# Re-laying the PSUM banks: one eight-bank tensor, q/k projection as two 64-row matmuls in banks 6 and 7, v / max-transpose / group statistics moved to bank 5

A Trainium2 kernel in raw Bass, reviewed for correctness before it was run.

## The reference

~~~python
import numpy as np
import jax
import jax.numpy as jnp
def _softmax(x, axis=-1):
    return jax.nn.softmax(x, axis=axis)
def _gelu(x):
    return jax.nn.gelu(x, approximate=True)
def _silu(x):
    return jax.nn.silu(x)
def _sigmoid(x):
    return jax.nn.sigmoid(x)
def _layernorm(x, axis=-1, eps=1e-05):
    m = jnp.mean(x, axis=axis, keepdims=True)
    v = jnp.var(x, axis=axis, keepdims=True)
    return (x - m) / jnp.sqrt(v + eps)
def _scatter_add(tgt, idx, src, axis=0):
    return tgt.at[idx].add(src)
def _segment_sum(src, seg, n):
    return jax.ops.segment_sum(src, seg, n)
kernel_name = 'mk_conv_seq_d2_conv_nchw256_r4_ece2c6'
def setup_inputs(seed: int=0):
    np.random.seed(seed)
    _w = jnp.asarray
    def _rec_inputs():
        import jax
        import jax.numpy as jnp
        _gk = jax.random.key(seed)
        x = -0.000125 + 0.9999 * jax.random.normal(jax.random.fold_in(_gk, 1), (32, 64, 16, 16), jnp.float32)
        return x
    x = _rec_inputs()
    def _L0_conv_setup():
        import jax, jax.numpy as jnp
        from jax import lax
        import numpy as np
        key = jax.random.key(seed)
        k1, k2, k3 = jax.random.split(key, 3)
        B, C, H, W = (32, 64, 16, 16)
        KC, KS = (5, 5)
        x = jax.random.normal(k1, (B, C, H, W), dtype=jnp.float32)
        w_c = jax.random.normal(k2, (1, 1, KC), dtype=jnp.float32) * 0.3
        w_s = jax.random.normal(k3, (1, 2, KS, KS), dtype=jnp.float32) * 0.2
        return {'x': x, 'w_c': w_c, 'w_s': w_s}
    _L0_conv_all = _L0_conv_setup()
    _L0_conv_in = {k: v for k, v in _L0_conv_all.items() if k in ('w_c', 'w_s')}
    del _L0_conv_all
    def _L1_conv_setup():
        import math
        import jax, jax.numpy as jnp
        import numpy as np
        CHANNELS = 64
        NUM_HEADS = 4
        GROUPS = 32
        EPS = 1e-05
        key = jax.random.key(seed)
        ks = jax.random.split(key, 7)
        b, c, h, w = (8, CHANNELS, 48, 48)
        return {'x': jax.random.normal(ks[0], (b, c, h, w), dtype=jnp.float32), 'gn_w': jax.random.uniform(ks[1], (c,), dtype=jnp.float32), 'gn_b': jax.random.normal(ks[2], (c,), dtype=jnp.float32) * 0.02, 'qkv_w': jax.random.normal(ks[3], (3 * c, c), dtype=jnp.float32) * (1.0 / math.sqrt(c)), 'qkv_b': jax.random.normal(ks[4], (3 * c,), dtype=jnp.float32) * 0.02, 'proj_w': jax.random.normal(ks[5], (c, c), dtype=jnp.float32) * (1.0 / math.sqrt(c)), 'proj_b': jax.random.normal(ks[6], (c,), dtype=jnp.float32) * 0.02}
    _L1_conv_all = _L1_conv_setup()
    _L1_conv_in = {k: v for k, v in _L1_conv_all.items() if k in ('gn_w', 'gn_b', 'qkv_w', 'qkv_b', 'proj_w', 'proj_b')}
    del _L1_conv_all
    return {'x': x, 'L0_conv_w_c': _L0_conv_in['w_c'], 'L0_conv_w_s': _L0_conv_in['w_s'], 'L1_conv_gn_w': _L1_conv_in['gn_w'], 'L1_conv_gn_b': _L1_conv_in['gn_b'], 'L1_conv_qkv_w': _L1_conv_in['qkv_w'], 'L1_conv_qkv_b': _L1_conv_in['qkv_b'], 'L1_conv_proj_w': _L1_conv_in['proj_w'], 'L1_conv_proj_b': _L1_conv_in['proj_b']}
def reference(x, L0_conv_w_c, L0_conv_w_s, L1_conv_gn_w, L1_conv_gn_b, L1_conv_qkv_w, L1_conv_qkv_b, L1_conv_proj_w, L1_conv_proj_b):
    import jax
    import jax.numpy as jnp
    def _L0_conv_ref(x, w_c, w_s):
        import jax, jax.numpy as jnp
        from jax import lax
        import numpy as np
        y = jnp.mean(x, axis=(2, 3))
        y = lax.conv_general_dilated(y[:, None, :], w_c, (1,), 'SAME')[:, 0, :]
        yc = jax.nn.sigmoid(x * y[:, :, None, None])
        avg_out = jnp.mean(yc, axis=1, keepdims=True)
        max_out = jnp.max(yc, axis=1, keepdims=True)
        sa_in = jnp.concatenate([avg_out, max_out], axis=1)
        sa = jax.nn.sigmoid(lax.conv_general_dilated(sa_in, w_s, (1, 1), 'SAME'))
        return yc * sa + x
    def _L1_conv_ref(x, gn_w, gn_b, qkv_w, qkv_b, proj_w, proj_b):
        import math
        import jax, jax.numpy as jnp
        import numpy as np
        CHANNELS = 64
        NUM_HEADS = 4
        GROUPS = 32
        EPS = 1e-05
        b, c, h, w = x.shape
        nh = NUM_HEADS
        hd = c // nh
        hw = h * w
        xg = x.reshape(b, GROUPS, c // GROUPS, h, w)
        mean = jnp.mean(xg, axis=(2, 3, 4), keepdims=True)
        var = jnp.mean(jnp.square(xg - mean), axis=(2, 3, 4), keepdims=True)
        xn = (xg - mean) * jax.lax.rsqrt(var + EPS)
        xn = xn.reshape(b, c, h, w) * gn_w[None, :, None, None] + gn_b[None, :, None, None]
        qkv = jnp.einsum('bchw,oc->bohw', xn, qkv_w) + qkv_b[None, :, None, None]
        q, k, v = jnp.split(qkv, 3, axis=1)
        q = q.reshape(b, nh, hd, hw)
        k = k.reshape(b, nh, hd, hw)
        v = v.reshape(b, nh, hd, hw)
        scale = 1.0 / math.sqrt(hd)
        attn = jnp.einsum('bndi,bndj->bnij', q, k) * scale
        attn = jax.nn.softmax(attn, axis=-1)
        out = jnp.einsum('bnij,bndj->bndi', attn, v)
        out = out.reshape(b, c, h, w)
        out = jnp.einsum('bchw,oc->bohw', out, proj_w) + proj_b[None, :, None, None]
        return x + out
    def _gn(v, G=32, eps=1e-05):
        B_, C_, H_, W_ = v.shape
        g = v.reshape(B_, G, C_ // G, H_, W_)
        m = jnp.mean(g, axis=(2, 3, 4), keepdims=True)
        s = jnp.var(g, axis=(2, 3, 4), keepdims=True)
        return ((g - m) / jnp.sqrt(s + eps)).reshape(v.shape)
    def _ln_c(v, eps=1e-06):
        m = jnp.mean(v, axis=1, keepdims=True)
        s = jnp.var(v, axis=1, keepdims=True)
        return (v - m) / jnp.sqrt(s + eps)
    def _ln_t(v, eps=1e-05):
        m = jnp.mean(v, axis=-1, keepdims=True)
        s = jnp.var(v, axis=-1, keepdims=True)
        return (v - m) / jnp.sqrt(s + eps)
    def _to_tokens(v):
        B_, C_, H_, W_ = v.shape
        return v.reshape(B_, C_, H_ * W_).transpose(0, 2, 1)
    def _from_tokens(t, like):
        B_, C_, H_, W_ = like.shape
        return t.transpose(0, 2, 1).reshape(B_, C_, H_, W_)
    x = _L0_conv_ref(x, L0_conv_w_c, L0_conv_w_s)
    x = _L1_conv_ref(x, L1_conv_gn_w, L1_conv_gn_b, L1_conv_qkv_w, L1_conv_qkv_b, L1_conv_proj_w, L1_conv_proj_b)
    return x
_drawn_inputs = setup_inputs
def setup_inputs(seed=0):
    import zlib
    import numpy as np
    out = dict(_drawn_inputs(seed))
    spreads = {}
    factors = {'L0_conv_w_c': 6.445,
     'L0_conv_w_s': 15.909,
     'L1_conv_gn_b': 2.963,
     'L1_conv_qkv_b': 3.23,
     'L1_conv_proj_b': 2.797}
    for name, (base, spread) in spreads.items():
        noise = np.random.default_rng([zlib.crc32(name.encode()), seed]).standard_normal(out[name].shape)
        drawn = base * np.exp(spread * noise) if base else spread * noise
        out[name] = jnp.asarray(drawn.astype(out[name].dtype))
    for name, factor in factors.items():
        out[name] = (out[name] * factor).astype(out[name].dtype)
    return out
~~~

## The kernel before

This version passed the check below.

~~~python
from contextlib import ExitStack
import concourse.bass as bass
from concourse import mybir
F32 = mybir.dt.float32
BF16 = mybir.dt.bfloat16
ALU = mybir.AluOpType
ACT = mybir.ActivationFunctionType
AX = mybir.AxisListType
P = 128
IMAGES, C, SIDE = 32, 64, 16
N = SIDE * SIDE
PAIRS = IMAGES // 2
HEADS, HD = 4, 16
TILES = N // P
KS = 5
GROUP = 4
GROUPS = PAIRS // GROUP
SLOTS = 6
KQ = SLOTS * HD
UNITS = 2 * HEADS
RING = 4
EARLY = (0, 1, GROUP)
EPS = 1e-5
LEAD = HEADS
SCALE = float(HD) ** -0.5
KPAD = SIDE * (SIDE + KS - 1)
C_DX, C_BAND = 0, KS * SIDE
PADC = C + KS - 1
C_IDENT = C_BAND + 2 * PADC
C_MEAN = C_IDENT + P
C_GROUP = C_MEAN + 2
C_END = C_GROUP + P
TSTRIDE = KPAD + P
def program(nc, x, w_rows, vecs, w_all, select, consts, out):
    ctx = ExitStack()
    with ctx:
        def sb(name, shape, dt=F32):
            return ctx.enter_context(nc.sbuf_tensor(name, shape, dt))
        def sem(name):
            return ctx.enter_context(nc.semaphore(name))
        bank = [ctx.enter_context(nc.psum_tensor(f"bank{i}", [P, 512], F32)) for i in range(8)]
        parts_dram = nc.dram_tensor("parts_dram", [RING, 3, 2, HD, HEADS * 2 * N], BF16).ap()
        gate_dram = nc.dram_tensor("gate_dram", [IMAGES, N], F32).ap()
        xall = sb("xall", [P, PAIRS, N])
        ycall = sb("ycall", [P, PAIRS, N])
        gate = sb("gate", [P, PAIRS, N])
        con = sb("con", [P, C_END])
        wall = sb("wall", [P, 448])
        vec = sb("vec", [P, 5])
        wrow = sb("wrow", [P, KS + 2 * KS * KS])
        ident = con[:, C_IDENT:C_IDENT + P]
        groupavg = con[:, C_GROUP:C_GROUP + P]
        identb = sb("identb", [P, P], BF16)
        ysum = sb("ysum", [P, PAIRS])
        tapprod = sb("tapprod", [P, KS, P])
        band = sb("band", [P, P])
        yscale = sb("yscale", [P, PAIRS])
        bandprod = sb("bandprod", [P, 2 * KS * SIDE * KS])
        bandrow = sb("bandrow", [P, TILES, 2, KS * SIDE])
        toep = sb("toep", [P, 2 * TILES * TSTRIDE])
        junk = sb("junk", [P, 1])
        maps = sb("maps", [P, TILES, 2, IMAGES])
        gate_s = sb("gate_s", [IMAGES, 2, N])
        sel = sb("sel", [2 * GROUP, 2 * P])
        warm = sb("warm", [P, 512], BF16)
        pbias = sb("pbias", [P, 1])
        bn6 = sb("bn6", [P, 6])
        mv = sb("mv", [P, 2])
        gmv = sb("gmv", [P, 2])
        sq = sb("sq", [P, 1])
        negvar = sb("negvar", [P, 1])
        vareps = sb("vareps", [P, 1])
        gna = sb("gna", [P, 1])
        gnb = sb("gnb", [P, 1])
        xn = sb("xn", [P, RING, N])
        z32 = sb("z32", [P, 2 * N])
        rest = sb("rest", [P, 2 * N])
        parts = sb("parts", [P, RING, 3, 2 * N], BF16)
        qs = sb("qs", [P, RING, HEADS, 2, N], BF16)
        ks = sb("ks", [P, RING, HEADS, 2, N], BF16)
        negmax = sb("negmax", [P, RING, P], BF16)
        maxrow = sb("maxrow", [16, RING, P], BF16)
        pt = sb("pt", [P, UNITS, TILES, N])
        vs = sb("vs", [P, RING, TILES, 2, HEADS, 2 * HD])
        rstd = sb("rstd", [P, 1])
        mhalf = sb("mhalf", [P, 1])
        eps = sb("eps", [P, 1])
        o_tok = sb("otok", [P, 2 * N // 32, 32])
        orec = sb("orec", [P, 2 * N // 32])
        onorm = sb("onorm", [P, 2 * N])
        yo = sb("yo", [P, RING, N])
        b_qk, b_v, b_p, w_gn, b_gn = (vec[:, i:i + 1] for i in range(5))
        w_qk = [wall[:, a * P:(a + 1) * P] for a in range(2)]
        w_v = wall[:, 256:384]
        w_p = wall[:, 384:448]
        yconv_bank, gate_bank = [bank[2], bank[6]], {0: bank[3], 1: bank[4], GROUP: bank[2]}
        s_bank = [bank[0], bank[1]]
        st_bank = [bank[2], bank[3]]
        o_bank = bank[4]
        z_bank = bank[5]
        v_psum = bank[6][:, 0:256]
        mt_psum = bank[6][:, 320:384].bitcast(BF16)
        y_psum = bank[7][:, 0:256]
        gs_psum = bank[6][:, 400:402]
        rows_in, con_in, ident_in, wall_in, vec_in, sel_in = sem("rows_in"), sem("con_in"), sem("ident_in"), sem("wall_in"), sem("vec_in"), sem("sel_in")
        x_in = [sem(f"x_in{g}") for g in range(GROUPS)]
        mhalf_ready, eps_ready = sem("mhalf_ready"), sem("eps_ready")
        identb_ready, fixed_ready = sem("identb_ready"), sem("fixed_ready")
        ysum_ready, yconv_ready, ys_ready = sem("ysum_ready"), sem("yconv_ready"), sem("ys_ready")
        yc_ready, yt_ready, maps_done = sem("yc_ready"), sem("yt_ready"), sem("maps_done")
        warm_ready, spread_ready, negmax_zero = sem("warm_ready"), sem("spread_ready"), sem("negmax_zero")
        prod_ready, band_ready, toep_zero, toep_in = sem("prod_ready"), sem("band_ready"), sem("toep_zero"), sem("toep_in")
        tapprod_ready, tap_ready, tables_ready = sem("tapprod_ready"), sem("tap_ready"), sem("tables_ready")
        sconv_ready, gate_ready = sem("sconv_ready"), sem("gate_ready")
        gate_out = [sem("gate_out0"), sem("gate_out1")]
        gate_in = [sem(f"gate_in{g}") for g in range(GROUPS)]
        pb_ready, pbias_ready = sem("pb_ready"), sem("pbias_ready")
        u_ready, x1_ready = sem("u_ready"), sem("x1_ready")
        gn_stat, gn_var, gn_shift = sem("gn_stat"), sem("gn_var"), sem("gn_shift")
        gs_ready, xn_ready = sem("gs_ready"), sem("xn_ready")
        z_ready, v_ready = sem("z_ready"), sem("v_ready")
        p1_ready, z32_ready = sem("p1_ready"), sem("z32_ready")
        split_step = sem("split_step")
        parts_out, stack_in = sem("parts_out"), [sem(f"stack_in{r}") for r in range(RING)]
        s_ready, max_done = sem("s_ready"), sem("max_done")
        mt_ready, mrow_ready, mrow_in = sem("mt_ready"), sem("mrow_ready"), sem("mrow_in")
        st_ready, exp_done = sem("st_ready"), sem("exp_done")
        vs_ready, pv_done = sem("vs_ready"), sem("pv_done")
        norm_step, y_ready = sem("norm_step"), sem("y_ready")
        sq_ready, negvar_ready, vareps_ready, rstd_ready, gn_scale = sem("sq_ready"), sem("negvar_ready"), sem("vareps_ready"), sem("rstd_ready"), sem("gn_scale")
        yo_ready, out_ready = sem("yo_ready"), sem("out_ready")
        stored = sem("stored")
        def wait(eng, semaphore, value):
            if not isinstance(value, int) or value > 0:
                eng.wait_ge(semaphore, value)
        def at(t, p):
            return t[:, p, :] if isinstance(p, int) else t[:, bass.ds(p, 1), :].rearrange("p a n -> p (a n)")
        AHEAD, BEHIND = 5, 2
        LOOP_FROM, LOOP_TO = 2, 10
        def stands_in(aside, k, u):
            if isinstance(k, int) and (k, u) in aside:
                aside[k, u]()
        def pipeline(eng, turn):
            def peeled(turns):
                for k in turns:
                    turn(k, lambda d, k=k: (k + d) % RING, lambda d, k=k: 0 <= k + d < PAIRS,
                         lambda d, k=k: (k + d) // RING + 1)
            peeled(range(-AHEAD, LOOP_FROM))
            with eng.Fori(0, (LOOP_TO - LOOP_FROM) // RING, 1) as laps:
                for j in range(LOOP_FROM, LOOP_FROM + RING):
                    turn(laps * RING + j, lambda d, j=j: (j + d) % RING, lambda d: True,
                         lambda d, j=j: laps + ((j + d) // RING + 1))
            peeled(range(LOOP_TO, PAIRS + BEHIND))
        def gate_write(eng, chunk, first, last):
            eng.wait_ge(gate_ready, chunk + 1)
            eng.dma_start(gate_dram[first:last, :], gate_s[0:last - first, chunk, :]).then_inc(gate_out[chunk], 16)
        def gate_read(eng, g):
            eng.wait_ge(gate_out[min(g, 1)], 16)
            for a in range(2):
                src = gate_dram[2 * g * GROUP:2 * (g + 1) * GROUP, :].rearrange("(q i) n -> i q n", i=2)[a]
                eng.dma_start(gate[C * a:C * (a + 1), g * GROUP:(g + 1) * GROUP, :],
                              src.unsqueeze(0).broadcast_to([C, GROUP, N])).then_inc(gate_in[g], 16)
        block = ctx.enter_context(nc.Block())
        @block.sync
        def _(sp):
            sp.dma_start(wrow[:, :], w_rows.partition_broadcast(P)).then_inc(rows_in, 16)
            sp.dma_start(con[:, 0:C_IDENT], consts[:, 0:C_IDENT]).then_inc(con_in, 16)
            for g in range(GROUPS):
                sp.dma_start(xall[:, g * GROUP:(g + 1) * GROUP, :],
                             x[2 * g * GROUP:2 * (g + 1) * GROUP].rearrange("(g i) c n -> (i c) g n", i=2)).then_inc(x_in[g], 16)
                if g == 0:
                    sp.dma_start(sel[:, :], select).then_inc(sel_in, 16)
                    sp.dma_start(con[:, C_IDENT:C_END], consts[:, C_IDENT:C_END]).then_inc(ident_in, 16)
            sp.wait_ge(toep_zero, 1)
            sp.wait_ge(band_ready, 2)
            for y in range(SIDE // TILES):
                r = slice(SIDE * y, SIDE * (y + 1))
                dst = toep[r, :].rearrange("p (a c) -> p a c", c=TSTRIDE)[:, :, y * SIDE:(y + KS) * SIDE]
                sp.dma_start(dst, bandrow[r, :, :, :].rearrange("p t m n -> p (t m) n")).then_inc(toep_in, 16)
            sp.dma_start(wall[:, :], w_all).then_inc(wall_in, 16)
            sp.dma_start(vec[:, :], vecs).then_inc(vec_in, 16)
            gate_write(sp, 0, 0, 2 * GROUP)
            gate_read(sp, 0)
            aside = {(-1, 1): lambda: gate_read(sp, 2), (0, 1): lambda: gate_read(sp, 3)}
            def turn(k, slot, has, lap):
                stands_in(aside, k, 0)
                if has(0):
                    wait(sp, mrow_ready, k + 1)
                    sp.dma_start(qs[KQ:KQ + 1, slot(0), :, :, :].rearrange("p h a (t n) -> p (h a t) n", t=TILES),
                                 maxrow[:, slot(0), :]).then_inc(mrow_in, 16)
                if has(2):
                    r = slot(2)
                    wait(sp, parts_out, 16 * (k + 3))
                    for first, q_parts, k_part in ((0, 3, 0), (3, 2, 1), (5, 1, 2)):
                        rows = slice(first * HD, (first + q_parts) * HD)
                        src_q = parts_dram[r, 0:q_parts, 0, :, :].rearrange("s d n -> d s n")
                        src_k = parts_dram[r, k_part, 1, :, :].unsqueeze(1).broadcast_to([HD, q_parts, HEADS * 2 * N])
                        sp.dma_start(qs[rows, r, :, :, :].rearrange("p h a n -> p (h a n)"), src_q).then_inc(stack_in[r], 16)
                        sp.dma_start(ks[rows, r, :, :, :].rearrange("p h a n -> p (h a n)"), src_k).then_inc(stack_in[r], 16)
                stands_in(aside, k, 1)
                if has(3):
                    r = slot(3)
                    wait(sp, split_step, 3 * (k + 4))
                    sp.dma_start(parts_dram[r].rearrange("s g d (h n) -> (g d h) s n", h=HEADS), parts[:, r, :, :]).then_inc(parts_out, 16)
                if has(-2):
                    wait(sp, out_ready, k - 1)
                    if isinstance(k, int):
                        dst = out[2 * (k - 2):2 * (k - 1)].rearrange("i c n -> (i c) n")
                    else:
                        dst = out[bass.ds(2 * (k - 2), 2)].rearrange("i c n -> (i c) n")
                    sp.dma_start(dst, at(xall, k - 2)).then_inc(stored, 16)
            pipeline(sp, turn)
            sp.wait_ge(stored, 16 * PAIRS)
        @block.gpsimd
        def _(pool):
            nc.gpsimd.memset(eps[:, :], EPS).then_inc(eps_ready, 1)
            nc.gpsimd.memset(mhalf[:, :], -0.5).then_inc(mhalf_ready, 1)
            nc.gpsimd.memset(warm[:, :], 0.0).then_inc(warm_ready, 1)
            nc.gpsimd.memset(negmax[:, :, :], 0.0).then_inc(negmax_zero, 1)
            nc.gpsimd.memset(toep[:, :], 0.0).then_inc(toep_zero, 1)
            pool.wait_ge(mhalf_ready, 1)
            pool.wait_ge(eps_ready, 1)
            pool.wait_ge(rows_in, 16)
            pool.wait_ge(con_in, 16)
            for d in range(KS):
                diagonal = con[:, C_BAND:C_IDENT].rearrange("p (i c) -> p i c", i=2)[:, :, d:d + C]
                nc.gpsimd.tensor_tensor(tapprod[:, d, :].rearrange("p (i c) -> p i c", i=2), diagonal,
                                        wrow[:, d:d + 1].unsqueeze(2).broadcast_to([P, 2, C]), ALU.mult).then_inc(tapprod_ready, 1)
            nc.gpsimd.memset(vs[:, :, :, :, :, :].rearrange("p r t a h d -> p (r t a h) d")[:, :, HD:2 * HD], 1.0).then_inc(fixed_ready, 1)
            pool.wait_ge(fixed_ready, 1)
            nc.gpsimd.memset(ks[KQ:KQ + 1, :, :, :, :], 1.0).then_inc(fixed_ready, 1)
            pool.wait_ge(fixed_ready, 2)
            pool.wait_ge(vec_in, 16)
            def turn(k, slot, has, lap):
                if has(5) and not (isinstance(k, int) and k + 5 in EARLY):
                    if isinstance(k, int) and k + 4 in EARLY:
                        pool.wait_ge(x1_ready, k + 5)
                    for g in [(k + 5) // GROUP] if isinstance(k, int) else range(1, GROUPS):
                        pool.wait_ge(gate_in[g], 32)
                    nc.gpsimd.tensor_tensor(at(ycall, k + 5), at(ycall, k + 5), at(gate, k + 5), ALU.mult).then_inc(u_ready, 1)
                    pool.wait_ge(u_ready, k + 6)
                    nc.gpsimd.tensor_tensor(at(xall, k + 5), at(ycall, k + 5), at(xall, k + 5), ALU.add).then_inc(x1_ready, 1)
                if has(4):
                    wait(pool, gn_var, k + 5)
                    nc.gpsimd.tensor_tensor(sq[:, :], gmv[:, 0:1], gmv[:, 0:1], ALU.mult).then_inc(sq_ready, 1)
                    wait(pool, sq_ready, k + 5)
                    nc.gpsimd.tensor_tensor(negvar[:, :], sq[:, :], gmv[:, 1:2], ALU.add).then_inc(negvar_ready, 1)
                    wait(pool, negvar_ready, k + 5)
                    nc.gpsimd.tensor_tensor(vareps[:, :], eps[:, :], negvar[:, :], ALU.subtract).then_inc(vareps_ready, 1)
                    wait(pool, vareps_ready, k + 5)
                    nc.gpsimd.tensor_tensor(rstd[:, :], vareps[:, :], mhalf[:, :], ALU.pow).then_inc(rstd_ready, 1)
                on_pool = has(3) and not (isinstance(k, int) and k + 3 == 0)
                if on_pool:
                    r = slot(3)
                    wait(pool, p1_ready, k + 4)
                    wait(pool, z32_ready, k + 4)
                    wait(pool, split_step, 3 * (k + 3))
                    nc.gpsimd.tensor_tensor(rest[:, :], z32[:, :], parts[:, r, 0, :], ALU.subtract).then_inc(split_step, 1)
                    wait(pool, split_step, 3 * (k + 3) + 1)
                if has(4):
                    wait(pool, rstd_ready, k + 5)
                    wait(pool, xn_ready, k + 4)
                    nc.gpsimd.tensor_tensor(gna[:, :], rstd[:, :], w_gn, ALU.mult).then_inc(gn_scale, 1)
                if on_pool:
                    nc.gpsimd.tensor_scalar(parts[:, r, 1, :], rest[:, :], 1.0, 0.0, ALU.mult, ALU.add).then_inc(split_step, 1)
                    wait(pool, split_step, 3 * (k + 3) + 2)
                    nc.gpsimd.tensor_tensor(parts[:, r, 2, :], rest[:, :], parts[:, r, 1, :], ALU.subtract).then_inc(split_step, 1)
                if has(-2) and not (isinstance(k, int) and k - 2 == PAIRS - 1):
                    wait(pool, yo_ready, k - 1)
                    nc.gpsimd.tensor_tensor(at(xall, k - 2), yo[:, slot(-2), :], at(xall, k - 2), ALU.add).then_inc(out_ready, 1)
            pipeline(pool, turn)
        @block.scalar
        def _(act):
            act.wait_ge(mhalf_ready, 1)
            nc.scalar.activation(junk[:, :], mhalf[:, :], ACT.Sigmoid).then_inc(tables_ready, 1)
            def channel_gate(g):
                act.wait_ge(yconv_ready, g + 1)
                nc.scalar.activation(yscale[:, g * GROUP:(g + 1) * GROUP], yconv_bank[g % 2][:, g * GROUP:(g + 1) * GROUP],
                                     ACT.Copy, scale=1.0 / N).then_inc(ys_ready, 1)
                act.wait_ge(ys_ready, g + 1)
                for p in range(g * GROUP, (g + 1) * GROUP):
                    nc.scalar.activation(ycall[:, p, :], xall[:, p, :], ACT.Sigmoid,
                                         scale=yscale[:, p:p + 1]).then_inc(yc_ready, 1)
            def spatial_gate(chunk, images):
                act.wait_ge(sconv_ready, chunk + 1)
                nc.scalar.activation(gate_s[0:images, chunk, :], bank[4][0:images, 0:N], ACT.Sigmoid).then_inc(gate_ready, 1)
            act.wait_ge(ident_in, 16)
            nc.scalar.copy(identb[:, :], ident).then_inc(identb_ready, 1)
            channel_gate(0)
            channel_gate(1)
            spatial_gate(0, 2 * GROUP)
            channel_gate(2)
            channel_gate(3)
            act.wait_ge(pbias_ready, 1)
            def rest_of_gates():
                spatial_gate(1, IMAGES - 2 * GROUP)
                gate_write(act, 1, 2 * GROUP, IMAGES)
            def exp_table():
                act.wait_ge(tables_ready, 1)
                nc.scalar.activation(junk[:, :], mhalf[:, :], ACT.Exp).then_inc(tables_ready, 1)
            aside = {(-2, 3): rest_of_gates, (-1, 0): lambda: gate_read(act, 1), (-1, 3): exp_table}
            def turn(k, slot, has, lap):
                for u in range(UNITS):
                    stands_in(aside, k, u)
                    if u == 0 and has(0):
                        wait(act, mt_ready, k + 1)
                        nc.scalar.copy(maxrow[:, slot(0), :], mt_psum[0:16, :]).then_inc(mrow_ready, 1)
                    if u == 5 and has(4):
                        wait(act, gn_shift, k + 5)
                        nc.scalar.activation(xn[:, slot(4), :], at(xall, k + 4), ACT.Identity, bias=gnb[:, 0:1], scale=gna[:, 0:1]).then_inc(xn_ready, 1)
                    if has(-1 if u < LEAD else 0):
                        wait(act, st_ready, UNITS * k + u - LEAD + 1)
                        if u == 0:
                            wait(act, pv_done, 2 * (k - 1))
                        if u == LEAD:
                            wait(act, pv_done, 2 * k - 1)
                        nc.scalar.activation(pt[:, (u + LEAD) % UNITS, :, :].rearrange("p t n -> p (t n)"), st_bank[u % 2][:, :],
                                             ACT.Exp, scale=SCALE).then_inc(exp_done, 1)
                    if u == 0 and has(3):
                        wait(act, z_ready, k + 4)
                        wait(act, parts_out, 16 * k)
                        nc.scalar.activation(parts[:, slot(3), 0, :], z_bank[:, :], ACT.Identity, bias=b_qk).then_inc(p1_ready, 1)
                    if u == 1 and has(3):
                        wait(act, split_step, 3 * (k + 2) + 1)
                        nc.scalar.activation(z32[:, :], z_bank[:, :], ACT.Identity, bias=b_qk).then_inc(z32_ready, 1)
                    if u == 2 and has(1):
                        wait(act, v_ready, k + 2)
                        nc.scalar.copy(vs[:, slot(1), :, :, :, :].rearrange("p t a h d -> p (t a h) d")[:, :, 0:HD],
                                       v_psum.rearrange("p (g d) -> p g d", d=HD)).then_inc(vs_ready, 1)
                    if u == 5 and has(-2) and not (isinstance(k, int) and k - 2 == PAIRS - 1):
                        wait(act, y_ready, k - 1)
                        if not has(3):
                            wait(act, out_ready, k - 5)
                        nc.scalar.activation(yo[:, slot(-2), :], y_psum, ACT.Identity, bias=pbias[:, 0:1]).then_inc(yo_ready, 1)
            pipeline(act, turn)
        @block.vector
        def _(dve):
            dve.wait_ge(rows_in, 16)
            dve.wait_ge(con_in, 16)
            rows = 2 * KS
            dx_mask = con[:, C_DX:C_DX + SIDE * KS].rearrange("p (x d) -> p x d", d=KS).unsqueeze(1).broadcast_to([P, rows, SIDE, KS])
            dx_w = wrow[:, KS:KS + rows * KS].rearrange("p (r d) -> p r d", d=KS).unsqueeze(2).broadcast_to([P, rows, SIDE, KS])
            nc.vector.tensor_tensor(bandprod[:, :].rearrange("p (r x d) -> p r x d", r=rows, d=KS), dx_mask, dx_w,
                                    ALU.mult).then_inc(prod_ready, 1)
            dve.wait_ge(prod_ready, 1)
            nc.vector.tensor_reduce(bandrow[:, 0, :, :].rearrange("p m n -> p (m n)"),
                                    bandprod[:, :].rearrange("p (n d) -> p n d", d=KS), AX.X, ALU.add).then_inc(band_ready, 1)
            dve.wait_ge(band_ready, 1)
            nc.vector.tensor_copy(bandrow[:, 1, :, :], bandrow[:, 0, :, :]).then_inc(band_ready, 1)
            dve.wait_ge(tapprod_ready, KS)
            nc.vector.tensor_reduce(band[:, :], tapprod[:, :, :].rearrange("p d c -> p c d"), AX.X, ALU.add).then_inc(tap_ready, 1)
            def ysums(g):
                dve.wait_ge(x_in[g], 16)
                nc.vector.tensor_reduce(ysum[:, g * GROUP:(g + 1) * GROUP], xall[:, g * GROUP:(g + 1) * GROUP, :],
                                        AX.X, ALU.add).then_inc(ysum_ready, 1)
            def channel_maps(first, last):
                for p in range(first, last):
                    dve.wait_ge(yt_ready, p + 1)
                    product = bank[p % 4][:, 0:2 * (P + 2)].rearrange("p (t n) -> p t n", t=TILES)
                    nc.vector.tensor_reduce(maps[:, :, 1, 2 * p:2 * p + 2],
                                            product[:, :, 0:P].rearrange("p t (i c) -> p t i c", c=C),
                                            AX.X, ALU.max).then_inc(maps_done, 1)
                    nc.vector.tensor_copy(maps[:, :, 0, 2 * p:2 * p + 2], product[:, :, P:P + 2]).then_inc(maps_done, 1)
            def early_x1(p):
                dve.wait_ge(spread_ready, EARLY.index(p) + 1)
                if p == GROUP:
                    dve.wait_ge(x1_ready, p)
                nc.vector.tensor_tensor(ycall[:, p, :], ycall[:, p, :], gate_bank[p][:, 0:N], ALU.mult).then_inc(u_ready, 1)
                dve.wait_ge(u_ready, p + 1)
                nc.vector.tensor_tensor(xall[:, p, :], ycall[:, p, :], xall[:, p, :], ALU.add).then_inc(x1_ready, 1)
            aside = {(-5, 0): lambda: early_x1(0), (-4, 0): lambda: early_x1(1), (-1, 0): lambda: early_x1(GROUP), (-4, 7): lambda: channel_maps(4, 8),
                     (-3, 2): lambda: channel_maps(8, 10), (-3, 3): lambda: channel_maps(10, 12), (-3, 7): lambda: channel_maps(12, 16)}
            ysums(0)
            ysums(1)
            channel_maps(0, GROUP)
            ysums(2)
            ysums(3)
            dve.wait_ge(pb_ready, 1)
            dve.wait_ge(vec_in, 16)
            nc.vector.tensor_tensor(pbias[:, :], bank[5][:, 0:1], b_p, ALU.add).then_inc(pbias_ready, 1)
            def turn(k, slot, has, lap):
                def last(d):
                    return isinstance(k, int) and k + d == PAIRS - 1
                def gn_stats(i):
                    p = k + 5
                    if i == 0:
                        wait(dve, x1_ready, p + 1)
                        op = nc.vector.bn_stats(bn6[:, :], at(xall, p))
                    elif i == 1:
                        op = nc.vector.bn_aggr(mv[:, :], bn6[:, :])
                    else:
                        wait(dve, gn_stat, 3 * p + 2)
                        op = nc.vector.scalar_tensor_tensor(mv[:, 1:2], mv[:, 0:1], mv[:, 0:1], mv[:, 1:2], ALU.mult, ALU.add)
                    op.then_inc(gn_stat, 1)
                def gn_group():
                    p = k + 5
                    wait(dve, gs_ready, p + 1)
                    wait(dve, gn_shift, p)
                    nc.vector.tensor_scalar(gmv[:, :], gs_psum, -1.0, None, ALU.mult).then_inc(gn_var, 1)
                def gn_shifts():
                    wait(dve, gn_scale, k + 5)
                    nc.vector.scalar_tensor_tensor(gnb[:, :], gmv[:, 0:1], gna[:, 0:1], b_gn, ALU.mult, ALU.add).then_inc(gn_shift, 1)
                def norm(i, d, image=None):
                    steps, sums = 4 * (k + d), 2 * (k + d + 1)
                    cols, blocks = slice(0, 2 * N), slice(0, 2 * N // 32)
                    if image is not None:
                        steps, sums = steps + 4 * image, sums - 1 + image
                        cols, blocks = slice(image * N, (image + 1) * N), slice(image * N // 32, (image + 1) * N // 32)
                    if i == 0:
                        wait(dve, pv_done, sums)
                        if image == 0:
                            dve.wait_ge(norm_step, steps)
                        op = nc.vector.transpose(o_tok[:, blocks, :].rearrange("p b c -> p (b c)"), o_bank[:, cols])
                    else:
                        wait(dve, norm_step, steps + i)
                        if i == 1:
                            op = nc.vector.reciprocal(orec[:, blocks], o_tok[:, blocks, HD])
                        elif i == 2:
                            op = nc.vector.tensor_tensor(o_tok[:, blocks, 0:HD], o_tok[:, blocks, 0:HD],
                                                         orec[:, blocks].unsqueeze(2).broadcast_to([P, blocks.stop - blocks.start, HD]), ALU.mult)
                        else:
                            if image == 0:
                                dve.wait_ge(y_ready, k + d)
                            op = nc.vector.transpose(onorm[:, cols], o_tok[:, blocks, :].rearrange("p b c -> p (b c)"))
                    op.then_inc(norm_step, 1)
                for u in range(UNITS):
                    stands_in(aside, k, u)
                    if u == 7 and has(5):
                        gn_group()
                    if has(1):
                        if isinstance(k, int) and k == -1 and u == 0:
                            dve.wait_ge(negmax_zero, 1)
                        wait(dve, s_ready, UNITS * (k + 1) + u + 1)
                        column = (u % HEADS * 2 + u // HEADS) * TILES
                        nc.vector.tensor_reduce(negmax[:, slot(1), column:column + TILES],
                                                s_bank[u % 2][:, :].rearrange("p (t n) -> p t n", t=TILES),
                                                AX.X, ALU.max, negate=True).then_inc(max_done, 1)
                    if u <= 2 and has(-2):
                        norm(u + 1, -2, 1 if last(-2) else None)
                    if u == 2 and isinstance(k, int) and k + 3 == 0:
                        dve.wait_ge(p1_ready, 1)
                        dve.wait_ge(z32_ready, 1)
                        nc.vector.tensor_tensor(rest[:, :], z32[:, :], parts[:, 0, 0, :], ALU.subtract).then_inc(split_step, 1)
                        dve.wait_ge(split_step, 1)
                        nc.vector.tensor_copy(parts[:, 0, 1, :], rest[:, :]).then_inc(split_step, 1)
                        dve.wait_ge(split_step, 2)
                        nc.vector.tensor_tensor(parts[:, 0, 2, :], rest[:, :], parts[:, 0, 1, :], ALU.subtract).then_inc(split_step, 1)
                    if u == 3 and has(5):
                        gn_stats(0)
                    if u == 4:
                        if has(5):
                            wait(dve, gn_stat, 3 * (k + 5) + 1)
                        if has(4):
                            gn_shifts()
                        if has(5):
                            gn_stats(1)
                    if u == 5 and has(5):
                        gn_stats(2)
                    if u == 4 and last(-1):
                        for i in range(4):
                            norm(i, -1, 0)
                    if u == 7 and has(-1):
                        norm(0, -1, 1 if last(-1) else None)
                    if u == 5 and last(-2):
                        dve.wait_ge(y_ready, PAIRS)
                        dve.wait_ge(out_ready, PAIRS - 1)
                        nc.vector.scalar_tensor_tensor(xall[:, PAIRS - 1, :], y_psum, pbias[:, 0:1], xall[:, PAIRS - 1, :],
                                                       ALU.add, ALU.add).then_inc(out_ready, 1)
            pipeline(dve, turn)
        @block.tensor
        def _(pe):
            def keep_busy(count, bank=bank[3]):
                for _ in range(count):
                    pe.matmul(bank[:, :], warm[:, 0:P], warm[:, :], start=True, stop=True)
            pe.wait_ge(warm_ready, 1)
            keep_busy(18, bank[5])
            def channel_conv(g):
                pe.wait_ge(ysum_ready, g + 1)
                if g >= 2:
                    pe.wait_ge(ys_ready, g - 1)
                pe.matmul(yconv_bank[g % 2][:, g * GROUP:(g + 1) * GROUP], band[:, :], ysum[:, g * GROUP:(g + 1) * GROUP],
                          start=True, stop=True).then_inc(yconv_ready, 1)
            def transposes(g):
                for p in range(g * GROUP, (g + 1) * GROUP):
                    pe.wait_ge(yc_ready, p + 1)
                    if p >= 4:
                        pe.wait_ge(maps_done, 2 * (p - 3))
                    if p == 6:
                        pe.wait_ge(ys_ready, 3)
                    if p == 7:
                        pe.wait_ge(u_ready, 1)
                    for t in range(TILES):
                        mm = pe.matmul(bank[p % 4][:, t * (P + 2):(t + 1) * (P + 2)], ycall[:, p, t * P:(t + 1) * P],
                                       con[:, C_IDENT:C_GROUP], start=True, stop=True)
                    mm.then_inc(yt_ready, 1)
            def spatial_conv(chunk, first, last):
                pe.wait_ge(maps_done, last)
                for t in range(TILES):
                    for m in range(2):
                        c = (2 * t + m) * TSTRIDE - t * P + KS // 2 * SIDE
                        mm = pe.matmul(bank[4][0:last - first, 0:N], maps[:, t, m, first:last], toep[:, c:c + N],
                                       start=(t == 0 and m == 0), stop=(t == TILES - 1 and m == 1))
                mm.then_inc(sconv_ready, 1)
            def spread_gate(p, chunk):
                pe.wait_ge(gate_ready, chunk + 1)
                pe.wait_ge(sel_in, 16)
                first = p % GROUP * P
                pe.matmul(gate_bank[p][:, 0:N], sel[:, first:first + P], gate_s[0:2 * GROUP, chunk, :],
                          start=True, stop=True).then_inc(spread_ready, 1)
            def transposes_2_3():
                transposes(2)
                transposes(3)
            aside = {(-5, 0): lambda: transposes(1), (-3, 2): transposes_2_3,
                     (-2, 2): lambda: spatial_conv(1, 2 * GROUP, IMAGES), (-2, 3): lambda: keep_busy(4), (-2, 4): lambda: spread_gate(GROUP, 1), (-1, 0): lambda: keep_busy(3),
                     (-4, 0): lambda: keep_busy(8, bank[5])}
            aside.update({(-1, u): lambda: keep_busy(2) for u in range(1, UNITS)})
            aside.update({(0, u): lambda: keep_busy(1, bank[4]) for u in range(UNITS)})
            pe.wait_ge(tap_ready, 1)
            channel_conv(0)
            pe.wait_ge(ident_in, 16)
            keep_busy(2, bank[5])
            channel_conv(1)
            keep_busy(3, bank[5])
            transposes(0)
            pe.wait_ge(toep_in, 16 * SIDE // TILES)
            spatial_conv(0, 0, 2 * GROUP)
            channel_conv(2)
            channel_conv(3)
            pe.wait_ge(wall_in, 16)
            pe.wait_ge(vec_in, 16)
            for a in range(2):
                mm = pe.matmul(bank[5][64 * a:64 * a + 64, 0:1], w_p, b_v, start=True, stop=True)
            mm.then_inc(pb_ready, 1)
            spread_gate(0, 0)
            spread_gate(1, 0)
            pe.wait_ge(identb_ready, 1)
            pe.wait_ge(fixed_ready, 2)
            pe.wait_ge(pbias_ready, 1)
            def turn(k, slot, has, lap):
                def s(u):
                    a, h = u // HEADS, u % HEADS
                    wait(pe, max_done, UNITS * (k + 1) + u - 1)
                    if u == 0:
                        wait(pe, stack_in[slot(1)], lap(1) * 96)
                    for t in range(TILES):
                        mm = pe.matmul(s_bank[u % 2][:, t * N:(t + 1) * N], qs[0:KQ, slot(1), h, a, t * P:(t + 1) * P],
                                       ks[0:KQ, slot(1), h, a, :], start=True, stop=True)
                    mm.then_inc(s_ready, 1)
                def st(u):
                    d, unit = (-1, u + LEAD) if u < LEAD else (0, u - LEAD)
                    a, h = unit // HEADS, unit % HEADS
                    wait(pe, exp_done, UNITS * k + u - LEAD - 1)
                    if unit == 0:
                        wait(pe, mrow_in, 16 * (k + 1))
                    for t in range(TILES):
                        mm = pe.matmul(st_bank[u % 2][:, t * N:(t + 1) * N], ks[0:KQ + 1, slot(d), h, a, t * P:(t + 1) * P],
                                       qs[0:KQ + 1, slot(d), h, a, :], start=True, stop=True)
                    mm.then_inc(st_ready, 1)
                def pv(a):
                    wait(pe, exp_done, UNITS * (k - 1) + HEADS * (a + 1))
                    if a == 1 and isinstance(k, int) and k == PAIRS:
                        pe.wait_ge(norm_step, 4 * (k - 1) + 1)
                    if a == 0:
                        wait(pe, norm_step, 4 * (k - 2) + 1)
                        wait(pe, vs_ready, k)
                    for t in range(TILES):
                        for h in range(HEADS):
                            mm = pe.matmul(o_bank[32 * h:32 * h + 32, a * N:(a + 1) * N], vs[:, slot(-1), t, a, h, :],
                                           pt[:, HEADS * a + h, t, :], start=(t == 0), stop=(t == TILES - 1))
                    mm.then_inc(pv_done, 1)
                def qk(a):
                    d = 4 - a
                    if a == 0:
                        wait(pe, xn_ready, k + 5)
                        wait(pe, z32_ready, k + 4)
                    mm = pe.matmul(z_bank[:, a * N:(a + 1) * N], w_qk[a], xn[:, slot(d), :], start=True, stop=True)
                    if a == 1:
                        mm.then_inc(z_ready, 1)
                def v():
                    wait(pe, mrow_ready, k + 1)
                    if has(4):
                        wait(pe, gn_var, k + 5)
                    for t in range(TILES):
                        mm = pe.matmul(v_psum[:, t * P:(t + 1) * P], xn[:, slot(1), t * P:(t + 1) * P], w_v, start=True, stop=True)
                    mm.then_inc(v_ready, 1)
                def proj():
                    wait(pe, norm_step, 4 * PAIRS + 4 if isinstance(k, int) and k == PAIRS + 1 else 4 * (k - 1))
                    wait(pe, yo_ready, k - 2)
                    for a in range(2):
                        for j in range(0, C, 32):
                            mm = pe.matmul(y_psum[C * a + j:C * a + j + 32, :], w_p[:, j:j + 32], onorm[:, a * N:(a + 1) * N],
                                           start=True, stop=True)
                    mm.then_inc(y_ready, 1)
                def groupstats():
                    wait(pe, gn_stat, 3 * (k + 6))
                    wait(pe, gn_var, k + 5)
                    if has(1):
                        wait(pe, vs_ready, k + 2)
                    elif isinstance(k, int) and k == -AHEAD:
                        pe.wait_ge(ys_ready, GROUPS)
                    mm = pe.matmul(gs_psum, groupavg, mv[:, :], start=True, stop=True)
                    mm.then_inc(gs_ready, 1)
                def maxt():
                    wait(pe, max_done, UNITS * (k + 1))
                    wait(pe, vs_ready, k + 1)
                    if has(4):
                        wait(pe, gn_var, k + 5)
                    mm = pe.transpose(mt_psum, negmax[:, slot(0), :], identb[:, :])
                    mm.then_inc(mt_ready, 1)
                for u in range(UNITS):
                    stands_in(aside, k, u)
                    if has(1):
                        s(u)
                    if has(-1 if u < LEAD else 0):
                        st(u)
                    if u == 0 and has(0):
                        maxt()
                    if u == 0 and has(3):
                        qk(1)
                    if u == 1 and has(1):
                        v()
                    if u == 2 and has(-1):
                        pv(0)
                    if u == 5 and has(-2):
                        proj()
                    if u == 5 and has(-1):
                        pv(1)
                    if u == 6 and has(5):
                        groupstats()
                    if u == 7 and has(4):
                        qk(0)
            pipeline(pe, turn)
def constants():
    import numpy as np
    c = np.zeros((P, C_END), np.float32)
    i, j = np.arange(P)[:, None], np.arange(P)[None, :]
    c[:, C_IDENT:C_IDENT + P] = i == j
    for r in range(P):
        c[r, C_BAND + r // C * PADC + r % C + KS // 2] = 1
    xp, d = np.arange(SIDE)[:, None], np.arange(KS)[None, :]
    for r in range(P):
        c[r, C_DX:C_DX + SIDE * KS] = (r % SIDE - xp + KS // 2 == d).reshape(-1)
    c[:, C_GROUP:C_GROUP + P] = 0.5 * (i // 2 == j // 2)
    c[:, C_MEAN:C_MEAN + 2] = (i // C == np.arange(2)[None, :]) / C
    sel = (np.arange(2 * GROUP)[:, None] == np.arange(2 * P)[None, :] // C).astype(np.float32)
    return c, sel
def kernel(x, L0_conv_w_c, L0_conv_w_s, L1_conv_gn_w, L1_conv_gn_b, L1_conv_qkv_w, L1_conv_qkv_b, L1_conv_proj_w, L1_conv_proj_b):
    import numpy as np
    import concourse.bacc as bacc
    from concourse.bass_utils import run_bass_kernel_spmd
    x, w_c, w_s, gn_w, gn_b, qkv_w, qkv_b, proj_w, proj_b = (np.asarray(a) for a in (
        x, L0_conv_w_c, L0_conv_w_s, L1_conv_gn_w, L1_conv_gn_b, L1_conv_qkv_w, L1_conv_qkv_b, L1_conv_proj_w, L1_conv_proj_b))
    w_rows = np.concatenate([w_c.reshape(-1), w_s[0, :, ::-1, :].reshape(-1)])
    qk = qkv_w[:2 * C].reshape(2, HEADS, HD, C).transpose(3, 0, 2, 1).reshape(C, 2 * C)
    w_all = np.zeros((P, 448), np.float32)
    w_all[0:C, 0:128] = qk
    w_all[C:P, 128:256] = qk
    w_all[0:C, 256:320] = qkv_w[2 * C:].T
    w_all[C:P, 320:384] = qkv_w[2 * C:].T
    vecs = np.zeros((P, 5), np.float32)
    vecs[:, 0] = qkv_b[:2 * C].reshape(2, HEADS, HD).transpose(0, 2, 1).reshape(-1)
    for h in range(HEADS):
        w_all[32 * h:32 * h + HD, 384:448] = proj_w[:, h * HD:(h + 1) * HD].T
        vecs[32 * h:32 * h + HD, 1] = qkv_b[2 * C + h * HD:2 * C + (h + 1) * HD]
    for i, v in ((2, proj_b), (3, gn_w), (4, gn_b)):
        vecs[0:C, i] = v
        vecs[C:P, i] = v
    con, sel = constants()
    arrays = {"x": x.reshape(IMAGES, C, N), "w_rows": w_rows, "vecs": vecs, "w_all": w_all, "select": sel, "consts": con}
    nc = bacc.Bacc("TRN2", target_bir_lowering=False, num_devices=1)
    args = [nc.dram_tensor(n, list(a.shape), F32, kind="ExternalInput").ap() for n, a in arrays.items()]
    out = nc.dram_tensor("out", [IMAGES, C, N], F32, kind="ExternalOutput").ap()
    program(nc, *args, out)
    r = run_bass_kernel_spmd(nc, [{n: np.ascontiguousarray(a) for n, a in arrays.items()}], core_ids=[0])
    return r.results[0]["out"].reshape(IMAGES, C, SIDE, SIDE)
~~~

## The change

The q/k projection of a pair used two 128-row matmuls whose weights were half zeros. The change contracts only the 64 rows that belong to each image, so the two matmuls sit in separate row halves of the array and can overlap. Their outputs therefore go to two different banks, the upper halves of banks 6 and 7, read by ScalarE as one strided operand of a single eight-bank PSUM tensor. The small v, transpose and group-statistics outputs take over bank 5, and both projection matmuls are issued together at the head of a turn, with waits added for the bank that z now shares with y.

~~~diff
--- before.py
+++ after.py
@@ -37,9 +37,10 @@
         def sb(name, shape, dt=F32):
             return ctx.enter_context(nc.sbuf_tensor(name, shape, dt))
         def sem(name):
             return ctx.enter_context(nc.semaphore(name))
-        bank = [ctx.enter_context(nc.psum_tensor(f"bank{i}", [P, 512], F32)) for i in range(8)]
+        banks = ctx.enter_context(nc.psum_tensor("banks", [P, 8, 512], F32))
+        bank = [banks[:, i, :] for i in range(8)]
         parts_dram = nc.dram_tensor("parts_dram", [RING, 3, 2, HD, HEADS * 2 * N], BF16).ap()
         gate_dram = nc.dram_tensor("gate_dram", [IMAGES, N], F32).ap()
         xall = sb("xall", [P, PAIRS, N])
         ycall = sb("ycall", [P, PAIRS, N])
@@ -89,20 +90,20 @@
         orec = sb("orec", [P, 2 * N // 32])
         onorm = sb("onorm", [P, 2 * N])
         yo = sb("yo", [P, RING, N])
         b_qk, b_v, b_p, w_gn, b_gn = (vec[:, i:i + 1] for i in range(5))
-        w_qk = [wall[:, a * P:(a + 1) * P] for a in range(2)]
+        w_qk = [wall[C * a:C * (a + 1), a * P:(a + 1) * P] for a in range(2)]
         w_v = wall[:, 256:384]
         w_p = wall[:, 384:448]
         yconv_bank, gate_bank = [bank[2], bank[6]], {0: bank[3], 1: bank[4], GROUP: bank[2]}
         s_bank = [bank[0], bank[1]]
         st_bank = [bank[2], bank[3]]
         o_bank = bank[4]
-        z_bank = bank[5]
-        v_psum = bank[6][:, 0:256]
-        mt_psum = bank[6][:, 320:384].bitcast(BF16)
+        z_psum = banks[:, 6:8, N:2 * N]
+        v_psum = bank[5][:, 0:256]
+        mt_psum = bank[5][:, 320:384].bitcast(BF16)
         y_psum = bank[7][:, 0:256]
-        gs_psum = bank[6][:, 400:402]
+        gs_psum = bank[5][:, 400:402]
         rows_in, con_in, ident_in, wall_in, vec_in, sel_in = sem("rows_in"), sem("con_in"), sem("ident_in"), sem("wall_in"), sem("vec_in"), sem("sel_in")
         x_in = [sem(f"x_in{g}") for g in range(GROUPS)]
         mhalf_ready, eps_ready = sem("mhalf_ready"), sem("eps_ready")
         identb_ready, fixed_ready = sem("identb_ready"), sem("fixed_ready")
@@ -318,12 +319,12 @@
                                              ACT.Exp, scale=SCALE).then_inc(exp_done, 1)
                     if u == 0 and has(3):
                         wait(act, z_ready, k + 4)
                         wait(act, parts_out, 16 * k)
-                        nc.scalar.activation(parts[:, slot(3), 0, :], z_bank[:, :], ACT.Identity, bias=b_qk).then_inc(p1_ready, 1)
+                        nc.scalar.activation(parts[:, slot(3), 0, :].rearrange("p (a n) -> p a n", a=2), z_psum, ACT.Identity, bias=b_qk).then_inc(p1_ready, 1)
                     if u == 1 and has(3):
                         wait(act, split_step, 3 * (k + 2) + 1)
-                        nc.scalar.activation(z32[:, :], z_bank[:, :], ACT.Identity, bias=b_qk).then_inc(z32_ready, 1)
+                        nc.scalar.activation(z32[:, :].rearrange("p (a n) -> p a n", a=2), z_psum, ACT.Identity, bias=b_qk).then_inc(z32_ready, 1)
                     if u == 2 and has(1):
                         wait(act, v_ready, k + 2)
                         nc.scalar.copy(vs[:, slot(1), :, :, :, :].rearrange("p t a h d -> p (t a h) d")[:, :, 0:HD],
                                        v_psum.rearrange("p (g d) -> p g d", d=HD)).then_inc(vs_ready, 1)
@@ -567,16 +568,17 @@
                         for h in range(HEADS):
                             mm = pe.matmul(o_bank[32 * h:32 * h + 32, a * N:(a + 1) * N], vs[:, slot(-1), t, a, h, :],
                                            pt[:, HEADS * a + h, t, :], start=(t == 0), stop=(t == TILES - 1))
                     mm.then_inc(pv_done, 1)
-                def qk(a):
-                    d = 4 - a
-                    if a == 0:
-                        wait(pe, xn_ready, k + 5)
-                        wait(pe, z32_ready, k + 4)
-                    mm = pe.matmul(z_bank[:, a * N:(a + 1) * N], w_qk[a], xn[:, slot(d), :], start=True, stop=True)
-                    if a == 1:
-                        mm.then_inc(z_ready, 1)
+                def qk():
+                    wait(pe, xn_ready, k + 4)
+                    wait(pe, z32_ready, k + 3)
+                    wait(pe, yo_ready, k - 2)
+                    if isinstance(k, int) and k == -3:
+                        pe.wait_ge(ys_ready, GROUPS)
+                    for a in range(2):
+                        mm = pe.matmul(z_psum[:, a, :], w_qk[a], xn[C * a:C * (a + 1), slot(3), :], start=True, stop=True)
+                    mm.then_inc(z_ready, 1)
                 def v():
                     wait(pe, mrow_ready, k + 1)
                     if has(4):
                         wait(pe, gn_var, k + 5)
@@ -585,8 +587,10 @@
                     mm.then_inc(v_ready, 1)
                 def proj():
                     wait(pe, norm_step, 4 * PAIRS + 4 if isinstance(k, int) and k == PAIRS + 1 else 4 * (k - 1))
                     wait(pe, yo_ready, k - 2)
+                    if has(3):
+                        wait(pe, z32_ready, k + 4)
                     for a in range(2):
                         for j in range(0, C, 32):
                             mm = pe.matmul(y_psum[C * a + j:C * a + j + 32, :], w_p[:, j:j + 32], onorm[:, a * N:(a + 1) * N],
                                            start=True, stop=True)
@@ -615,9 +619,9 @@
                         st(u)
                     if u == 0 and has(0):
                         maxt()
                     if u == 0 and has(3):
-                        qk(1)
+                        qk()
                     if u == 1 and has(1):
                         v()
                     if u == 2 and has(-1):
                         pv(0)
@@ -626,10 +630,8 @@
                     if u == 5 and has(-1):
                         pv(1)
                     if u == 6 and has(5):
                         groupstats()
-                    if u == 7 and has(4):
-                        qk(0)
             pipeline(pe, turn)
 def constants():
     import numpy as np
     c = np.zeros((P, C_END), np.float32)
~~~

## The check

The check is the build for the chip, then a run in the instruction-level simulator with its race detector on. The run must end, and the outputs must be finite and agree with the reference within bounds. The ways it can end:

A. it passes
B. a data race: two accesses to the same memory (SBUF, PSUM or DRAM) that nothing orders, a PSUM bank conflict among them
C. a semaphore race: a wait that different increments can meet, or an increment or clear that is not ordered with a wait and can change what the wait sees
D. deadlock or hang: instructions wait on each other for ever, whether the build finds the cycle, the simulator stops, or the run times out
E. NaN or inf turns up in an output or on the way
F. wrong values: finite, but they differ from the reference by more than the check allows
G. a read of memory that was never written or still holds another tile's data, or an access out of bounds
H. the build refuses the kernel: no space, an operand or instruction that the hardware rules do not allow, or a check of the builder such as low-precision accumulation
I. the chip stops the program with an error

## The review, before the run

**Views.** `bank = [banks[:, i, :] for i in range(8)]` gives 2 KiB views with a row step of 4096 floats. The tensor is 16 KiB per partition, exactly PSUM. All later uses slice, rearrange or bitcast an access pattern, which the kernel already did elsewhere. `z_psum` is [128, 2, 256] and both ScalarE outputs are rearranged to match.

**Row-tiled matmuls.** `w_qk[1]` is partitions 64–127, columns 128–255, where `w_all[C:P, 128:256] = qk` sits. `xn[C * a:C * (a + 1), ...]` starts on the same partition. The dropped rows were zeros, so the values hold. The two row tiles write banks 6 and 7, so the rule against row tiles sharing a bank (Trainium skill, PSUM page) is kept.

**Bank 7, z against y.**
- `qk()` at turn k waits `yo_ready, k - 2`. Pair k-3 was projected at turn k-1 and its read makes the count k-2, so this is correct.
- `proj` waits `z32_ready, k + 4` when `has(3)`. That is the second read of pair k+3, so this is correct.
- The last pair's y is read by VectorE when no z remains.

**Bank 6.** The early users are `yconv_bank[1]`, and the first `qk()` at k = -3 waits `ys_ready, GROUPS`. Safe.

**Counts and deadlock.** `xn_ready, k + 4` is met by ScalarE at u = 5 of turn k-1. `z32_ready, k + 3` is met at u = 1 of turn k-1. At k = -3 the needs are xn 1 and ys 4, both produced without PE work beyond k = -4. ScalarE's z32 at turn k depends on PE work at u = 0 and 1, ahead of `proj` at u = 5. No cycle.

**Bank 5, steady state.** v, mt and gs move together. Their mutual waits (`mrow_ready`, `gn_var`, `vs_ready`) carry over unchanged.

**Bank 5, prologue.** This place deserves the least trust. Bank 5 is also the target of the PE warm-up matmuls.
- The early ones and the `pb` product are closed off by `pe.wait_ge(pbias_ready, 1)` before the pipeline starts.
- One remains inside it: `(-4, 0): lambda: keep_busy(8, bank[5])`. It was harmless when bank 5 held z, first written at k = -4, u = 7.

Trace it now:
- At k = -5, u = 6, `groupstats()` writes `gs_psum = bank[5][:, 400:402]` for pair 0 and raises `gs_ready` to 1.
- At k = -5, u = 7, VectorE's `gn_group` waits `gs_ready` 1 and reads `gs_psum` into `gmv`, raising `gn_var` to 1.
- At k = -5, u = 7, PE does nothing; the old `qk(0)` needed `has(4)`, which is false there.
- At k = -4, u = 0, `stands_in` runs first. PE issues eight matmuls over `bank[:, :]`, all 512 columns of bank 5 on all partitions. `keep_busy` contains no wait.

PE's next wait on `gn_var` ≥ 1 is in `groupstats` at k = -4, u = 6, after those eight matmuls. So a PE write to columns 400–401 and VectorE's read of the same bytes are unordered. It is also a PE write and a VectorE read of one bank and quadrant, which the PSUM page describes as a collision.

PE needs no handoff before the first warm-up matmul, whereas VectorE must first see the semaphore. The zeros from `warm` could therefore reach the statistics and leave pair 0 with mean 0 and variance `EPS`. The race detector should report the missing order before any value comparison.

**Other keep_busy targets.** The calls at (-2, 3) and (-1, u) use bank 3, and those at (0, u) use bank 4. The change does not touch these banks.

**Uninitialised reads and NaN.** Every new PSUM read follows a full write through `z_ready`, `v_ready`, `mt_ready` or `gs_ready`. Zeroed statistics would stay finite because `EPS` is added.

Chances: A 3%, B 87%, C 1%, D 1%, E 1%, F 3%, G 1%, H 3%, I 0%.

Forecast: B

## The result

The version failed with a data race.

~~~text
PsumBankConflict: PSUM bank conflict (core 0): DVE READ(banks) and the earlier PE WRITE(banks) both use PSUM bank 5, partitions 0-31, and nothing orders them: the earlier instruction is PE instruction #60 and engine DVE is only synchronized with PE instructions through #52. Two engines may not access one 2048-byte PSUM bank within the same 32-partition quadrant at the same time, reads included and whether or not their bytes overlap (here partitions 0-127 on PE and 0-127 on DVE): the bank is one single-ported RAM per partition and the hardware does not arbitrate. On trn2 the NEFF runs to completion and NRT reports TRAINIUM_NC_ERROR_TYPE_PSUM_COLLISION (NRT_EXEC_COMPLETED_WITH_ERR, code 1004), a colliding read can return corrupted data and a colliding Activation or DVE write is mostly dropped; measured for every pairing of a PE write, an Activation read or write and a DVE read or write in one block, clean across quadrants and across banks. Order the two with a semaphore wait, or put them on different banks. (neuron-cc's scheduler fences such pairs, in a pass concourse does not run; Tile serializes the accesses to each PSUM bank.)
Prior Instruction I-2141 :  PE Matmult out=[dt.float32@banks_set+2560:[[4096, 128], [1, 512]]] in=[dt.bfloat16@warm_set:[[512, 128], [1, 512]], dt.bfloat16@warm_set:[[512, 128], [1, 128]]] start_tensor_calc=True stop_tensor_calc=True tile_size=(128, 128) tile_position=(0, 0) 
Current Instruction I-1375 : DVE TensorScalarPtr wait:S[gs_ready]>=1 out=[dt.float32@gmv_set:[[2, 128], [1, 2]]] in=[dt.float32@banks_set+2960:[[4096, 128], [1, 2]], -1] op0=AluOpType.mult reverse0=False op1=AluOpType.bypass reverse1=False apply_transpose=False is_tensor_scalar_addr=False is_scalar_tensor_tensor=False is_tensor_tensor_scan=False negate_second_output=False  update:S[gn_var]++1
~~~

## The repair

A later version passed the same check. Against the failing version:

~~~diff
--- before.py
+++ after.py
@@ -513,7 +513,7 @@
                 transposes(3)
             aside = {(-5, 0): lambda: transposes(1), (-3, 2): transposes_2_3,
                      (-2, 2): lambda: spatial_conv(1, 2 * GROUP, IMAGES), (-2, 3): lambda: keep_busy(4), (-2, 4): lambda: spread_gate(GROUP, 1), (-1, 0): lambda: keep_busy(3),
-                     (-4, 0): lambda: keep_busy(8, bank[5])}
+                     (-4, 0): lambda: keep_busy(8, bank[7])}
             aside.update({(-1, u): lambda: keep_busy(2) for u in range(1, UNITS)})
             aside.update({(0, u): lambda: keep_busy(1, bank[4]) for u in range(UNITS)})
             pe.wait_ge(tap_ready, 1)
~~~

## Why

The fault is a leftover filler burst on PE that shares a bank with data VectorE may not have read yet. The change moved `gs_psum` from bank 6 to `bank[5][:, 400:402]`. It left the aside `(-4, 0): lambda: keep_busy(8, bank[5])` as it was.

Before the change bank 5 held z. The first write of z was the old `qk(0)` at k = -4, u = 7, later on the same engine, so a burst at k = -4, u = 0 touched nothing live. After the change bank 5 already holds group statistics one turn earlier.

Order of events:
- PE, k = -5, u = 6: `groupstats()` writes `gs_psum` and raises `gs_ready` to 1.
- VectorE, k = -5, u = 7: `gn_group()` waits `gs_ready` ≥ 1 and then reads `gs_psum` into `gmv`.
- PE, k = -5, u = 7: PE issues nothing.
- PE, k = -4, u = 0: `stands_in` runs first and issues eight matmuls over all 512 columns of bank 5. `keep_busy` holds no wait. PE's next wait on `gn_var` ≥ 1 comes only in `groupstats` at k = -4, u = 6.

The tool's numbers agree with a count of PE matmuls in code order:

| Work | Matmuls | Running total |
|---|---|---|
| first warm-up burst | 18 | 18 |
| `channel_conv(0)`, burst of 2, `channel_conv(1)`, burst of 3 | 7 | 25 |
| `transposes(0)` | 8 | 33 |
| `spatial_conv(0, ...)` | 4 | 37 |
| two `channel_conv` | 2 | 39 |
| `pb` product | 2 | 41 |
| two `spread_gate` | 2 | 43 |
| `transposes(1)` | 8 | 51 |
| `groupstats()` for pair 0 | 1 | 52 |
| `keep_busy(8, bank[5])` | 8 | 60 |

VectorE is synchronized "through #52", which is the `groupstats` matmul whose semaphore it waited on. Instruction #60 is the last matmul of the burst. The offsets fit too: 2560 is 5 × 512, the start of bank 5, and 2960 is 2560 + 400, the start of `gs_psum`. The bytes themselves overlap, so this is more than two accesses that share a bank.

The repair is the single line that sends the burst to `bank[7]`. At k = -4 nothing has used bank 7. Its next writer after the burst is `qk()` at k = -3, on PE and with `start=True`, so program order places the burst before it. ScalarE first reads bank 7 after `z_ready`, which follows that write. The conflicting access is gone, so this cures the fault and does not merely silence the check.

The repaired version differs from the failing one in that line only and passes. The rest of the re-layout, including the z/y sharing and the row-half matmuls, therefore needed no correction to pass this check.

A wait on `gn_var` ≥ 1 before the burst would also order the two accesses; that is not run. The output values of the failing version are not shown. Zeroed statistics for pair 0 are a possible outcome, not an observed one.

## On a chip

It can fail there, by the Trainium skill's PSUM page: a TensorE write and a VectorE read that overlap in time in one bank and quadrant raise `PSUM_COLLISION`, the run ends with status 1004, and the colliding read can return wrong data. Even without exact overlap, the code lets the burst overwrite the two statistics columns before they are read. Neither outcome was run on a chip.

## The review in hindsight

The forecast was right in letter, place and mechanism. The deciding step was to list every remaining user of the re-assigned bank, the warm-up filler included: "One remains inside it: `(-4, 0): lambda: keep_busy(8, bank[5])`". The review then traced PE and VectorE from k = -5, u = 6 to k = -4, u = 0 and found no wait in between.

It also saw why the same line was harmless before, since bank 5 then held z, which was first written at k = -4, u = 7. Its checks of banks 6 and 7 and of the semaphore counts are supported by the repair, which changes none of those lines. The suggestion that pair 0 could get mean 0 stays unconfirmed. No real flaw shows.

## What to carry to other kernels

When a buffer moves to another PSUM bank, search for every instruction that uses the new bank, directly or through an alias, including warm-up or filler matmuls whose results nobody reads. Such an instruction still writes the bank, so each read or write by another engine in the same bank and quadrant must be ordered against it by a semaphore. Compare the first use of the new tenant with the last use of the old one, turn by turn in the prologue, because the steady-state waits may not cover it.
